# A change to a kernel

A Trainium2 kernel in raw Bass. Each change is traced through the code before it is run; then its result is given, and at the end why.

## The inputs

The reference program's inputs, by name, type and shape:

~~~text
x: float32 [4, 256, 128]
ctx_768: float32 [4, 512, 96]
L0_xattn_Wq: float32 [128, 512]
L0_xattn_Wk: float32 [96, 512]
L0_xattn_Wv: float32 [96, 512]
L0_xattn_Wo: float32 [512, 128]
L0_xattn_bo: float32 [128]
L0_ffn_w1: float32 [128, 512]
L0_ffn_b1: float32 [512]
L0_ffn_w2: float32 [512, 128]
L0_ffn_b2: float32 [128]
L1_xattn_Wq: float32 [128, 128]
L1_xattn_bq: float32 [128]
L1_xattn_Wk: float32 [96, 128]
L1_xattn_bk: float32 [128]
L1_xattn_Wv: float32 [96, 128]
L1_xattn_bv: float32 [128]
L1_xattn_W1: float32 [128, 256]
L1_xattn_b1: float32 [256]
L1_xattn_W2: float32 [256, 128]
L1_xattn_b2: float32 [128]
L1_ffn_Wg: float32 [128, 8]
L1_ffn_W1: float32 [8, 128, 512]
L1_ffn_W2: float32 [8, 512, 128]
L1_ffn_W3: float32 [8, 128, 512]
~~~

## The kernel

This version passes the check below. Parts that the changes do not touch are left out, as marked.

~~~python
from contextlib import ExitStack
import concourse.bass as bass
from concourse import mybir
ALU = mybir.AluOpType
ACT = mybir.ActivationFunctionType
F32 = mybir.dt.float32
F16 = mybir.dt.float16
I32 = mybir.dt.int32
AX_X = mybir.AxisListType.X
P = 128
B = 4
S = 256
T = 2
C = 512
CD = 96
KT = C // P
# ... lines 17 to 19 left out
FF = 4
# ... lines 21 to 26 left out
SEL0 = 64
SEL1 = 96
VW = DH1 + 1
# ... lines 30 to 35 stand in the diff
        "ident": 3.46, "down0": 0.76, "q1_ln": 5.19, "q1_xn": 5.34, "q1_xT": 1.66, "q1": 9.34, "k1": 2.61,
        "bounce": 9.52, "sT": 0.08, "oT": (4.08, 0.82), "aT": (3.6, 0.93), "y0": (3.23, 1.35), "v0": (4.7, 1.22),
        "k0": (-3.25, 0.76), "q0_ln": -6.62, "q0_xn": -1.88, "q0_xT": -0.3, "q0": (0.99, 0.95), "v1": 0.3,
        "zeros": -0.77, "wipe": -3.06, "init": (1.9, 2.63), "stack": 2.57, "rows": 3.42},
# ... lines 40 to 48 left out
SHIFTED = {
# ... lines 50 to 117 left out
    (7, 'send'): 24.75, (7, 'shares'): 16.74, (7, 'slope'): 9.45, (7, 'split'): (-0.51, 1.6), (7, 'stack'): 4.54,
    (7, 'stage'): (1.81, 1.72), (7, 'up0'): (-2.99, 0.88), (7, 'v1'): 0.87, (7, 'y0'): (-2.38, 1.92),
    (7, 'y1'): 9.74}
REST = [(0.12, 'oT1', 3, 0), (0.72, 'oT1', 3, 1), (1.17, 'aT1', 3), (1.4, 'h1', 3), (1.55, 'y1', 3),
# ... lines 122 to 129 stand in the diff
        heads = H0 if it < B else H1
        if place >= heads:
            it, place = it + 1, place - heads
        placed.append((it, place, len(placed), step))
# ... lines 134 to 145 left out
    for it in range(2 * B):
# ... lines 147 to 149 left out
        def step(name, *what, n=0):
            place = SHIFTED.get((it, name), at[name])
# ... lines 152 to 220 left out
        if it == 2 * B - 2:
# ... lines 222 to 226 left out
            for q in range(GROUPS):
                step("gT", "gT", 0, q, n=q)
    order = [what for _, _, _, what in sorted(placed)]
    placed = []
    for k in range(2 * SLOTS):
# ... lines 232 to 238 stand in the diff
                ("xT", "q1", b), ("q1", b), ("y1", b), ("ln", "ex", b), ("xn", "ex", b), ("xT", "ex", b), ("logits", b)]
        at = [order.index(what) for what in turn]
        assert at == sorted(at), turn
    return order
# ... lines 243 to 248 left out
def tokens(put, b, n):
# ... lines 250 to 253 left out
def build(nc, t, out):
    ctx = ExitStack()
    with ctx:
        def sb(name, shape, dt=F32):
            return ctx.enter_context(nc.sbuf_tensor(name, shape, dt))
        def sem(name):
            return ctx.enter_context(nc.semaphore(name))
        def sems(name, n):
            return [sem(f"{name}{i}") for i in range(n)]
        ident = sb("ident", [P, P])
        x_sb = sb("x_sb", [P, B * T, P])
        cT = sb("cT", [CD, 2, B * C], F16)
# ... lines 266 to 291 left out
        qS = sb("qS", [P, 2, H1, S], F16)
        kx = sb("kx", [P, 2, M0, C], F16)
        qx = sb("qx", [P, 2, M0, S], F16)
        v0 = sb("v0", [P, 2, KT, H0 * DH0])
        VR = VW * H1 + 32 - VW
        v1 = v0[:, 0, :, :].rearrange("p k n -> p (k n)")[:, 0:2 * KT * VR].rearrange("p (b k n) -> p b k n", b=2, k=KT)
        stage = v0[:, 1, 0:2, :]
        probs = sb("probs", [P, 8, KT * S])
        raw = probs[:, 0:2, :].rearrange("p a b -> p (a b)")[:, 0:B * KT * CD].rearrange("p (c d) -> p c d", d=CD)
        wc_in = probs[0:CD, 2:4, :].rearrange("p a b -> p (a b)")[:, 0:2 * H0 * DH0 + 2 * P]
        xn = sb("xn", [P, 2, T, P])
        xT = sb("xT", [P, 2, S])
        late = kS[:, 0, :, :].rearrange("p h n -> p (h n)").bitcast(F32)
        room = kx[:, :, :, :].rearrange("p s m n -> p (s m n)").bitcast(F32)
        at = [0]
        def part(n, dt=F32):
            n = -(-n * (2 if dt is F16 else 4) // 4)
            at[0] += n
            v = room[:, at[0] - n:at[0]]
            return v if dt is F32 else v.bitcast(dt)
        xe = qx[:, :, :, :].rearrange("p s m n -> p (s m n)").bitcast(F32).rearrange("p (t n) -> p t n", n=P)
# ... lines 313 to 327 left out
        lg = part(9 * NT * E).rearrange("p (i t e) -> p i t e", i=9, t=NT)
        mask = part(NT * E, F16).rearrange("p (t e) -> p t e", e=E)
        tiles_of = part(4 * E).rearrange("p (i e) -> p i e", e=E)
        turn = part(SLOTS)
# ... lines 332 to 344 stand in the diff
        fixed = [v.rearrange("p (i n) -> p i n", n=FF * S) for v in (
            kS[:, 1, :, :].rearrange("p h n -> p (h n)").bitcast(F32), region[:, 16384:24576].bitcast(F32))]
        warm_in = qx[:, 0, 0:2, :].rearrange("p m n -> p (m n)")
        psums = sb("psums", [P, 4, S])
        mrow = sb("mrow", [4, S], F16)
        sg = probs[:, 0, :].rearrange("p (a b) -> p a b", a=2)
        hp = probs[:, 1, :].rearrange("p (a b) -> p a b", a=2)
# ... lines 352 to 365 stand in the diff
        ld_wk0, ld_w0, ld_wc, ld_w1, ld_w2 = (sem(f"ld_{n}") for n in ("wk0", "w0", "wc", "w1", "w2"))
        wc_hi, wc_split, c_hi = sem("wc_hi"), sem("wc_split"), sem("c_hi")
        ld_stage = sems("ld_stage", 2)
        stage_free = sem("stage_free")
        stack_copied = sem("stack_copied")
        warm_set = sem("warm_set")
        const_pe, zero_kb, stack_init = sem("const_pe"), sem("zero_kb"), sem("stack_init")
        misc_full = sems("misc_full", 4)
        misc_free = sems("misc_free", 4)
        ln_var, ln_rstd, ln_xn = sem("ln_var"), sem("ln_rstd"), sem("ln_xn")
        k_hi, q_hi = sem("k_hi"), sem("q_hi")
        kA_landed, qA_landed = sems("kA_landed", 2), sems("qA_landed", 2)
        kB_landed, qB_landed = sem("kB_landed"), sem("qB_landed")
        kS_landed, qS_landed = sems("kS_landed", 2), sems("qS_landed", 2)
        k_bounced, q_bounced = sem("k_bounced"), sem("q_bounced")
        rows_set = sem("rows_set")
        sc_full, sc_free = sems("sc_full", 2), sems("sc_free", 2)
        sums_set = sem("sums_set")
        av_done, o_free = sem("av_done"), sem("o_free")
        f0b1_set, breaks, nodes, hidden = sem("f0b1_set"), sem("breaks"), sem("nodes"), sem("hidden")
        gate_dif, gate_exp, ex_kept = sem("gate_dif"), sem("gate_exp"), sem("ex_kept")
        mask_set, slots_set, experts_set = sem("mask_set"), sem("slots_set"), sem("experts_set")
        zeroed, sent, taken_hi = sem("zeroed"), sem("sent"), sem("taken_hi")
        ld_taken = sems("ld_taken", GROUPS)
        gu_full, sg_done, hp_done, hT_full, hh_done, hl_done = (sem(n) for n in ("gu_full", "sg_done", "hp_done", "hT_full", "hh_done", "hl_done"))
# ... lines 391 to 396 stand in the diff
        order = schedule()
        norms = [tuple(at) for kind, *at in order if kind == "ln"]
        misc = {}
        ring = {"short": False, 0: 0, 1: 0, 2: 0, 3: 0}
        def misc_take(pe, key):
            bank = len(misc) % 4 if not ring["short"] else 2 + len(misc) % 2
            ring[bank] += 1
            use = ring[bank]
            if use > 1:
                pe.wait_ge(misc_free[bank], use - 1)
            misc[key] = (bank, use)
            return p_misc[:, bank, :], misc_full[bank]
        def misc_wait(eng, key):
            bank, use = misc[key]
            eng.wait_ge(misc_full[bank], use)
            return p_misc[:, bank, :], misc_free[bank]
        def misc_done(eng, key):
# ... lines 414 to 419 stand in the diff
            return b * 2 + g if layer == 0 else B * 2 + b * 4 + g
        @block.tensor
        def _(pe):
            def transposes(key, parts):
                ps, full = misc_take(pe, key)
                at = 0
                for src in parts:
                    k, m = src.shape
                    last = pe.transpose(ps[0:m, at:at + k], src, ident[0:k, 0:k])
                    at += k
                last.then_inc(full, 1)
            def context(b):
# ... lines 432 to 436 left out
            def warm(n):
# ... lines 438 to 440 left out
            def keys0(b, m):
# ... lines 442 to 445 left out
                ps, full = misc_take(pe, ("k0", b, m))
                for i, (ws, cs) in enumerate(((0, 0), (1, 0), (0, 1))):
                    last = pe.matmul(ps, wc[:, ws, m * P:(m + 1) * P], cT[:, cs, b * C:(b + 1) * C], start=(i == 0), stop=(i == 2))
                last.then_inc(full, 1)
            def values0(b, kt):
                if b == 0 and kt == 0:
                    pe.wait_ge(wc_split, 2)
                ps, full = misc_take(pe, ("v0", b, kt))
                for i, (cs, ws) in enumerate(((0, 0), (0, 1), (1, 0))):
                    last = pe.matmul(ps, cT[:, cs, b * C + kt * P:b * C + (kt + 1) * P], wc[:, ws, H0 * DH0:2 * H0 * DH0],
                                     start=(i == 0), stop=(i == 2))
                last.then_inc(full, 1)
# ... lines 458 to 464 stand in the diff
                    pe.wait_ge(ld_w0, 16)
                misc_done(pe, ("xT", "q0", b))
                ps, full = misc_take(pe, ("q0", b, i))
# ... lines 468 to 470 left out
                last.then_inc(full, 1)
            def maxima(layer, b, h):
# ... lines 473 to 483 left out
                for i in range(T):
                    ps, full = misc_take(pe, ("max", layer, b, h, i))
                    pe.matmul(ps, q[:, i * P:(i + 1) * P], k, start=True, stop=True).then_inc(full, 1)
            def rows(layer, b, g):
# ... lines 488 to 491 left out
            def scores(layer, b, h):
# ... lines 493 to 552 left out
            def project0(b, i):
# ... lines 554 to 556 left out
                ps, full = misc_take(pe, ("y0", b, i))
# ... lines 558 to 560 left out
            def up0(b, i):
                n = norms.index(("f", b))
                misc_done(pe, ("xT", "f", b))
                ps, full = misc_take(pe, ("h0", b, i))
# ... lines 565 to 568 left out
            def down0(b):
                pe.wait_ge(hidden, b + 1)
                ps, full = misc_take(pe, ("z0", b))
# ... lines 572 to 576 left out
                last.then_inc(full, 1)
            def keys1(b):
                if b == 0:
                    pe.wait_ge(ld_w2, 16 * 9)
                ps, full = misc_take(pe, ("k1", b))
# ... lines 582 to 584 left out
                last.then_inc(full, 1)
            def values1(b):
                ps, full = misc_take(pe, ("v1", b))
# ... lines 588 to 592 left out
                last.then_inc(full, 1)
            def queries1(b):
                n = norms.index(("q1", b))
                misc_done(pe, ("xT", "q1", b))
                ps, full = misc_take(pe, ("q1", b))
                pe.matmul(ps[:, 0:S], wq1[:, :], xT[:, n % 2, :], start=True, stop=True).then_inc(full, 1)
# ... lines 599 to 606 left out
            def up1(b):
                misc_done(pe, ("aT1", b))
                ps, full = misc_take(pe, ("h1", b))
                for f in range(2):
                    last = pe.matmul(ps[:, f * S:(f + 1) * S], f1w1[:, f * P:(f + 1) * P], aT[:, 0:S], start=True, stop=True)
                last.then_inc(full, 1)
            def down1(b):
                misc_done(pe, ("h1", b))
                ps, full = misc_take(pe, ("y1", b))
# ... lines 616 to 619 left out
                last.then_inc(full, 1)
            def logits(b):
                n = norms.index(("ex", b))
                misc_done(pe, ("xT", "ex", b))
                ps, full = misc_take(pe, ("logits", b))
                for i in range(T):
                    last = pe.matmul(ps[:, i * E:(i + 1) * E], xT[:, n % 2, i * P:(i + 1) * P], wg[:, :], start=True, stop=True)
                last.then_inc(full, 1)
            def count(half):
                pe.wait_ge(mask_set, half + 1)
                if half == 0:
                    pe.wait_ge(consts_set, 1)
                ps, full = misc_take(pe, ("count", half))
                pe.matmul(ps[:, 0:NT * E], before[:, :], mask[:, :, :].rearrange("p i e -> p (i e)"), start=True, stop=False)
                for i in range(NT - 1):
                    n = NT - 1 - i
                    pe.matmul(ps[:, (i + 1) * E:NT * E], all_ones[:, :], mask[:, i, :].unsqueeze(1).broadcast_to([P, n, E]),
                              start=False, stop=(i == NT - 2))
                for i in range(NT):
                    last = pe.matmul(ps[:, NT * E:NT * E + E], all_ones[:, :], mask[:, i, :], start=(i == 0), stop=(i == NT - 1))
# ... lines 640 to 646 stand in the diff
                    pe.wait_ge(experts_set, half + 1)
                misc_done(pe, ("gT", half, j // 4))
                chosen[k] = pe.value_load(expert_id[0:1, half, j:j + 1], min_val=0, max_val=E - 1)
# ... lines 650 to 663 left out
            def hidden_t(k):
# ... lines 665 to 672 left out
            def down(k):
                pe.wait_ge(hl_done, k + 1)
                ps, full = misc_take(pe, ("ym", k))
                for f in range(FF):
                    w = ew2[:, bass.ds(chosen[k], 1), f, :, :].rearrange("p e s n -> p (e s n)")
                    pe.matmul(ps[:, 0:2 * P], hh[:, k % 2, 0, f * P:(f + 1) * P], w, start=(f == 0), stop=False)
                for f in range(FF):
                    w = ew2[:, bass.ds(chosen[k], 1), f, 0, :].rearrange("p e n -> p (e n)")
# ... lines 681 to 687 stand in the diff
            for kind, *at in order:
                if kind in steps:
                    steps[kind](*at)
        @block.vector
        def _(dve):
            chain = [0]
            def link(ins):
                chain[0] += 1
                ins.then_inc(dve_chain, 1)
                dve.wait_ge(dve_chain, chain[0])
            def norm(kind, b):
# ... lines 699 to 708 left out
            def normed(kind, b):
                n = norms.index((kind, b))
                dve.wait_ge(ln_rstd, n + 1)
                if n >= 2:
                    misc_done(dve, ("xT", *norms[n - 2]))
# ... lines 714 to 720 stand in the diff
            def split_w(n):
                cols = slice(0, H0 * DH0) if n == 0 else slice(H0 * DH0, None)
                dve.wait_ge(wc_hi, n + 1)
                dve.tensor_tensor(wc[:, 1, cols], wc_in[:, cols], wc[:, 0, cols], ALU.subtract).then_inc(wc_split, 1)
            def context(b):
                dve.wait_ge(c_hi, b + 1)
                ps, free = misc_wait(dve, ("cT", b))
                cols = slice(b * C, (b + 1) * C)
                dve.tensor_tensor(cT[:, 1, cols], ps[0:CD, :], cT[:, 0, cols], ALU.subtract).then_inc(free, 1)
            def keys0(b, m):
                dve.wait_ge(k_hi, b * M0 + m + 1)
                ps, free = misc_wait(dve, ("k0", b, m))
                dve.tensor_tensor(kx[:, 1, m, :], ps, kx[:, 0, m, :], ALU.subtract).then_inc(free, 1)
            def queries0(b, i):
                dve.wait_ge(q_hi, b * 2 + i + 1)
                ps, free = misc_wait(dve, ("q0", b, i))
                dve.tensor_tensor(qx[:, 1, 2 * i:2 * i + 2, :].rearrange("p m n -> p (m n)"), ps,
                                  qx[:, 0, 2 * i:2 * i + 2, :].rearrange("p m n -> p (m n)"), ALU.subtract).then_inc(free, 1)
            def maxima(layer, b, h):
                for i in range(T):
                    ps, free = misc_wait(dve, ("max", layer, b, h, i))
                    dve.tensor_reduce(mx[:, b % 2, i, h:h + 1], ps, AX_X, ALU.max).then_inc(free, 1)
            def init(n):
# ... lines 744 to 747 left out
            def rows(layer, b, g):
                heads = slice(4 * g, 4 * g + 4)
                dst = qB[SEL0:SEL0 + 4, b % 2, heads, :] if layer == 0 else qS[SEL1:SEL1 + 4, b % 2, heads, :]
                misc_done(dve, ("rows", layer, b, g))
                dve.tensor_copy(dst, mrow[:, :].unsqueeze(1).broadcast_to([4, 4, S])).then_inc(rows_set, 1)
                dve.wait_ge(rows_set, group_number(layer, b, g) + 1)
            def sums_t(b):
                ps, free = misc_wait(dve, ("sT", b))
                dve.reciprocal(rden[:, :, 0:H0], ps.rearrange("p (i h r) -> p i h r", i=T, r=32)[:, :, :, 0]).then_inc(free, 1)
                misc_done(dve, ("sT", b))
            def heads_t(b, i):
                ps, free = misc_wait(dve, ("oT", b, i))
                dve.tensor_tensor(a0[:, :].rearrange("p (h d) -> p h d", h=H0), ps.rearrange("p (h d) -> p h d", h=H0),
                                  rden[:, i, 0:H0].unsqueeze(2).broadcast_to([P, H0, DH0]), ALU.mult).then_inc(free, 1)
            def add_to_x(b, key, bias, tiles=slice(0, T)):
                ps, free = misc_wait(dve, key)
                n = tiles.stop - tiles.start
                tokens, biased = x_sb[:, b * T:(b + 1) * T, :][:, tiles, :], ytmp[:, tiles, :]
                dve.tensor_tensor(biased, ps[:, 0:n * P].rearrange("p (a b) -> p a b", a=n),
                                  bias.unsqueeze(1).broadcast_to([P, n, P]), ALU.add).then_inc(free, 1)
                misc_done(dve, key)
                link(dve.tensor_tensor(tokens, tokens, biased, ALU.add))
            def project0(b, i):
                if b == 0 and i == 0:
                    dve.wait_ge(ld_w1, 16 * 6)
                    dve.tensor_scalar(f0b1x[:, :], f0b1[:, :], FIX, None, ALU.mult).then_inc(f0b1_set, 1)
# ... lines 774 to 779 left out
            def floor(b):
                N, F, G, Y1 = (fixed[b // 2][:, i, :] for i in range(4))
                link(dve.tensor_scalar(G, N, -(STEP - 1) / 2, BREAK, ALU.add, ALU.add))
                dve.scalar_tensor_tensor(F, G, BREAK, N, ALU.subtract, ALU.subtract).then_inc(breaks, 1)
# ... lines 784 to 796 left out
            def add0(b):
                ps, free = misc_wait(dve, ("z0", b))
# ... lines 799 to 805 left out
            def keys1(b):
                dve.wait_ge(k_hi, B * M0 + b + 1)
                ps, free = misc_wait(dve, ("k1", b))
                dve.scalar_tensor_tensor(kx[:, 1, 0, :], ps, bk1[:, 0:1], kx[:, 0, 0, :], ALU.add, ALU.subtract).then_inc(free, 1)
            def values1(b):
                ps, free = misc_wait(dve, ("v1", b))
# ... lines 812 to 818 left out
            def queries1(b):
                dve.wait_ge(q_hi, 2 * B + b + 1)
                ps, free = misc_wait(dve, ("q1", b))
                dve.scalar_tensor_tensor(qx[:, 1, 0, :], ps[:, 0:S], bq1[:, 0:1], qx[:, 0, 0, :], ALU.add, ALU.subtract).then_inc(free, 1)
            def heads_t1(b, i):
                ps, free = misc_wait(dve, ("oT1", b, i))
                cols = ps.rearrange("p (h r) -> p h r", r=32)
                link(dve.reciprocal(rden[:, i, :], cols[:, :, DH1]))
                dve.tensor_tensor(a0[:, i * P:(i + 1) * P].rearrange("p (h d) -> p h d", h=H1), cols[:, :, 0:DH1],
                                  rden[:, i, :].unsqueeze(2).broadcast_to([P, H1, DH1]), ALU.mult).then_inc(free, 1)
            def add1(b):
                add_to_x(b, ("y1", b), f1b2[:, :])
            def logits(b):
                ps, free = misc_wait(dve, ("logits", b))
# ... lines 833 to 835 left out
                dve.tensor_copy(lg[:, 0, b * T:(b + 1) * T, :], ps[:, 0:T * E].rearrange("p (t e) -> p t e", t=T)).then_inc(free, 1)
            def route(half):
# ... lines 838 to 840 left out
                def wide(v):
                    return v.unsqueeze(2).broadcast_to([P, NT, E])
                link(dve.tensor_reduce(top, logit, AX_X, ALU.max))
                dve.tensor_tensor(dif, logit, wide(top), ALU.subtract).then_inc(gate_dif, 1)
            def shares(half):
                ex, prob = (lg[:, i, :, :] for i in (2, 3))
# ... lines 847 to 866 left out
            def best(half):
# ... lines 868 to 874 left out
            def place(half):
                tiles, first, end, part = (tiles_of[:, i, :] for i in range(4))
                pos, slotted, this, other = (lg[:, i, :, :] for i in (6, 7, 8, 1))
                high, both = slot[:, 1, :], slot[:, 2, :]
                def wide(v):
                    return v.unsqueeze(2).broadcast_to([P, NT, E])
                if half == 0:
                    dve.wait_ge(consts_set, 1)
                ps, free = misc_wait(dve, ("count", half))
# ... lines 884 to 887 left out
                dve.scalar_tensor_tensor(pos, first.unsqueeze(1).broadcast_to([P, NT, E]), float(P),
                                         ps[:, 0:NT * E].rearrange("p (i e) -> p i e", i=NT), ALU.mult, ALU.add).then_inc(free, 1)
                misc_done(dve, ("count", half))
                link(dve.scalar_tensor_tensor(slotted, pos, 1.0, mask[:, :, :], ALU.add, ALU.mult))
# ... lines 892 to 897 stand in the diff
                                       end.unsqueeze(1).broadcast_to([P, SLOTS, E]), ALU.is_ge))
                link(dve.tensor_reduce(expert[:, :], past[:, :, :], AX_X, ALU.add))
                dve.tensor_scalar(expert_id[:, half, :], expert[:, :], E - 1.0, None, ALU.min).then_inc(experts_set, 1)
                link(dve.tensor_tensor(this, slotted, wide(high), ALU.is_equal))
                link(dve.tensor_tensor(this, this, comb[:, :, :], ALU.mult))
                link(dve.tensor_tensor(other, comb[:, :, :], this, ALU.subtract))
                dve.tensor_reduce(share[:, half, 0, :], other, AX_X, ALU.add)
                link(dve.tensor_reduce(share[:, half, 1, :], this, AX_X, ALU.add))
            def taken_t(half, q):
                dve.wait_ge(taken_hi, half * GROUPS + q + 1)
# ... lines 908 to 913 stand in the diff
                    dve.wait_ge(hT_full, k - 1)
                dve.tensor_tensor(hp[:, k % 2, :], sg[:, k % 2, :], p_sc[:, k % 2, :], ALU.mult).then_inc(hp_done, 1)
            def low(k):
                dve.wait_ge(hh_done, k + 1)
# ... lines 918 to 937 stand in the diff
        @block.scalar
        def _(act):
            def copy_out(dst, key, src=lambda ps: ps):
                ps, free = misc_wait(act, key)
                act.copy(dst, src(ps)).then_inc(free, 1)
# ... lines 943 to 952 left out
            def context(b):
                ps, _free = misc_wait(act, ("cT", b))
                act.copy(cT[:, 0, b * C:(b + 1) * C], ps[0:CD, :]).then_inc(c_hi, 1)
            def keys0(b, m):
                if b and m == 0:
                    stacked(act, b)
                ps, _free = misc_wait(act, ("k0", b, m))
                act.copy(kx[:, 0, m, :], ps).then_inc(k_hi, 1)
            def values0(b, kt):
                copy_out(v0[:, b % 2, kt, :], ("v0", b, kt))
            def xt(kind, b):
                n = norms.index((kind, b))
                copy_out(xT[:, n % 2, :], ("xT", kind, b), lambda ps: ps[:, 0:S])
            def queries0(b, i):
                if b and i == 0:
                    stacked(act, b)
                ps, _free = misc_wait(act, ("q0", b, i))
                act.copy(qx[:, 0, 2 * i:2 * i + 2, :].rearrange("p m n -> p (m n)"), ps).then_inc(q_hi, 1)
            def rows(layer, b, g):
# ... lines 972 to 998 left out
            def up0(b, i):
                if b == 0 and i == 0:
                    act.wait_ge(f0b1_set, 1)
                ps, free = misc_wait(act, ("h0", b, i))
# ... lines 1003 to 1028 left out
            def up1(b):
                ps, free = misc_wait(act, ("h1", b))
# ... lines 1031 to 1035 left out
            def taken_t(half, q):
# ... lines 1037 to 1048 left out
            def high(k):
                act.wait_ge(hT_full, k + 1)
                if k >= 2:
                    misc_wait(act, ("ym", k - 2))
                act.copy(hh[:, k % 2, 0, :], p_o[:, k % 2, :]).then_inc(hh_done, 1)
            def result(k):
                ps, _free = misc_wait(act, ("ym", k))
# ... lines 1056 to 1058 left out
            steps = {"split_w": split_w, "cT": context, "k0": keys0, "v0": values0, "xT": xt, "q0": queries0, "rows": rows, "sc": softmax, "av": outputs,
# ... lines 1060 to 1065 left out
        def _(pool):
            chain = [0]
            def link(ins):
                chain[0] += 1
                ins.then_inc(pool_chain, 1)
                pool.wait_ge(pool_chain, chain[0])
            def norm(kind, b):
# ... lines 1073 to 1080 left out
            def init(n):
# ... lines 1082 to 1100 left out
            def sums(b, h):
# ... lines 1102 to 1107 left out
                tiles = [probs[:, h % 8, kt * S:(kt + 1) * S] for kt in range(KT)]
                link(pool.tensor_tensor(psums[:, h % 4, :], tiles[0], tiles[1], ALU.add))
                link(pool.tensor_tensor(psums[:, h % 4, :], psums[:, h % 4, :], tiles[2], ALU.add))
                pool.tensor_tensor(psums[:, h % 4, :], psums[:, h % 4, :], tiles[3], ALU.add).then_inc(sums_set, 1)
                pool.wait_ge(sums_set, u + 1)
            def send(half):
# ... lines 1114 to 1135 stand in the diff
                link(pool.memset(before[:, :], 1.0))
                pool.affine_select(out=before[:, :], in_=before[:, :], compare_op=ALU.is_gt, fill=0.0, base=0,
                                   pattern=[[1, P]], channel_multiplier=-1)
                for j in range(SLOTS):
                    last = pool.memset(turn[:, j:j + 1], float(j))
                last.then_inc(consts_set, 1)
            def split(c):
                w, e = (c % 2, c // 2) if c < 2 * E else (2, c - 2 * E)
                pool.wait_ge(ld_stage[c % 2], 16 * (c // 2 + 1))
                if w < 2:
                    high, low, whole = ew[w][:, e, 0, :], ew[w][:, e, 1, :], stage[:, c % 2, :]
                else:
                    high, low, whole = ew2[:, e, :, 0, :], ew2[:, e, :, 1, :], stage[:, c % 2, :].rearrange("p (f n) -> p f n", f=FF)
                link(pool.tensor_copy(high, whole))
                pool.tensor_tensor(low, whole, high, ALU.subtract).then_inc(stage_free, 1)
# ... lines 1151 to 1154 left out
            pool.sem_inc(const_pe, 1)
            link(pool.memset(mhalf[:, :], -0.5))
            link(pool.memset(node_bias[:, 0:1], -BREAK / FIX))
# ... lines 1158 to 1164 stand in the diff
        @block.sync
        def _(sp):
            def row(v):
# ... lines 1168 to 1180 left out
            def stack0(b):
                def part(dst, src, i, low, landed):
                    sp.dma_start(dst[:, b % 2, i::2, :], src[64 * i:64 * i + 64, low, :, :]).then_inc(landed, 16)
# ... lines 1184 to 1198 left out
            def bounce(b):
# ... lines 1200 to 1204 left out
            def stack1(b):
# ... lines 1206 to 1209 left out
                for i in range(2):
                    heads = slice(8 * i, 8 * i + 8)
                    for scr, dst, landed in ((dk, kS, kS_landed), (dq, qS, qS_landed)):
                        if dst is qS and i == 0:
                            sp.wait_ge(q_bounced, 32 * (b + 1))
                            if b == 1:
                                sp.wait_ge(zeroed, 32)
                        view = scr[b].rearrange("s (d h) n -> (s d) h n", h=H1)
                        sp.dma_start(dst[0:3 * DH1, b % 2, heads, :], view[:, heads, :]).then_inc(landed[i], 16)
            def zeros():
# ... lines 1220 to 1223 left out
            def stage_in(c):
# ... lines 1225 to 1231 left out
                dst = stage[:, c % 2, :]
                if w == 2:
                    dst = dst.rearrange("p (f d) -> p f d", f=FF)
                sp.dma_start(dst, experts[w][e]).then_inc(ld_stage[c % 2], 16)
            def fetch(half):
                sp.wait_ge(sent, 16 * 2 * NT * (half + 1))
                if half == 0:
                    sp.wait_ge(sc_full[1], head_number(1, B - 1, 0))
                for q in range(GROUPS):
# ... lines 1241 to 1258 stand in the diff
                sp.dma_start(wo0[:, :, :], t["L0_xattn_Wo"].rearrange("(m p) n -> p m n", p=P)).then_inc(ld_w1, 16)
                sp.dma_start(f0w1[:, :], t["L0_ffn_w1"]).then_inc(ld_w1, 16)
                sp.dma_start(f0w2[:, :, :], t["L0_ffn_w2"].rearrange("(m p) n -> p m n", p=P)).then_inc(ld_w1, 16)
# ... lines 1262 to 1264 left out
                for dst, src in ((wq1, "L1_xattn_Wq"), (f1w1, "L1_xattn_W1"),
                                 (wg, "L1_ffn_Wg"), (f1b1, "L1_xattn_b1"), (bq1, "L1_xattn_bq"), (bk1, "L1_xattn_bk")):
                    sp.dma_start(dst[:, :], t[src]).then_inc(ld_w2, 16)
# ... lines 1268 to 1274 stand in the diff
            sp.wait_ge(stored, 16 * B * T)
_INS = ['x', 'ctx_768', 'L0_xattn_Wq', 'L0_xattn_Wk', 'L0_xattn_Wv', 'L0_xattn_Wo', 'L0_xattn_bo', 'L0_ffn_w1', 'L0_ffn_b1',
        'L0_ffn_w2', 'L0_ffn_b2', 'L1_xattn_Wq', 'L1_xattn_bq', 'L1_xattn_Wk', 'L1_xattn_bk', 'L1_xattn_Wv', 'L1_xattn_bv',
        'L1_xattn_W1', 'L1_xattn_b1', 'L1_xattn_W2', 'L1_xattn_b2', 'L1_ffn_Wg', 'L1_ffn_W1', 'L1_ffn_W2', 'L1_ffn_W3']
def kernel(**inputs):
# ... lines 1280 to 1285 left out
    for name in _INS:
# ... lines 1287 to 1289 left out
        if name in ("L1_xattn_Wq", "L1_xattn_bq", "L1_xattn_Wk", "L1_xattn_bk"):
            axis = 0 if a.shape[1] == 1 else 1
# ... lines 1292 to 1299 left out
~~~

## The check

Each version is built for the chip and then run in the instruction-level simulator with its race detector on. The run must end, and the outputs must be finite and agree with the reference within bounds. A version can fail by a data race, a semaphore race, a deadlock, NaN or inf, wrong values, a read of memory that it has not written, or a refusal by the build. The simulator fills memory that was never written with NaN and refuses most reads of bytes that still belong to an earlier tile. The race detector takes semaphore waits and drains, with what follows from them, as order. Queue order serves between TensorE's matmuls and transposes, except in the row-tile case below; on another engine it does not order a compute instruction's write after an earlier compute instruction's read, whatever the distance. It also counts as data races, when nothing orders them, two engines on one PSUM bank and 32-partition quadrant, reads included; two matmuls from different row tiles of one tiling mode into one bank and quadrant; and two Pool instructions in which different Q7 cores both read or both write the same 16 partitions, the cores being counted from each operand's start partition. A wait on an engine's compute instruction covers its earlier compute instructions. Most reads of SBUF or PSUM bytes last written under another tensor's name are refused, padding included.

## Change 1, to the kernel above

~~~diff
--- before.py
+++ after.py
@@ -30,6 +30,7 @@
 NT = B * T // 2
 SLOTS = 2 * NT + E - 1
 GROUPS = -(-SLOTS // 4)
+WIDE = P + 2
 PLACES = {
     0: {"max": (1.86, 0.79), "sum": -0.41, "av": (3.3, 0.77), "f_ln": -2.84, "f_xn": -2.17, "f_xT": 4.05,
         "up0": (1.6, 0.1), "round": 7.85, "floor": 1.73, "nodes": -2.0, "slope": 6.04, "interp": 1.03,
@@ -122,8 +123,8 @@
         (1.93, 'ln', 'ex', 3), (2.05, 'xn', 'ex', 3), (3.06, 'xT', 'ex', 3), (3.27, 'logits', 3),
         (3.29, 'route', 1), (3.51, 'shares', 1), (3.63, 'compare', 1), (3.68, 'rank', 1), (4.61, 'best', 1),
         (4.79, 'count', 1), (4.84, 'place', 1), (5.44, 'send', 1), (8.85, 'fetch', 1), (13.62, 'gT', 1, 0),
-        (13.86, 'gT', 1, 1), (17.72, 'gT', 1, 2), (18.76, 'gT', 1, 3), (19.42, 'pick', 0), (20.61, 'mix', 0, 0),
-        (21.99, 'mix', 0, 1), (26.65, 'mix', 0, 2), (31.47, 'mix', 0, 3)]
+        (13.86, 'gT', 1, 1), (17.72, 'gT', 1, 2), (18.76, 'gT', 1, 3), (17.5, 'pick', 0), (19.7, 'pick', 1), (21.7, 'pick', 2),
+        (23.7, 'pick', 3), (20.9, 'mix', 0, 0), (22.9, 'mix', 0, 1), (24.9, 'mix', 0, 2), (26.9, 'mix', 0, 3), (0.3, 'numbers'), (19.55, 'dest')]
 def schedule():
     placed = []
     def put(it, place, *step):
@@ -232,7 +233,7 @@
         placed += [(k, ("gu", k)), (k + 1.3, ("hT", k)), (k + 2.6, ("dn", k))]
     placed += [(at, tuple(what)) for at, *what in REST]
     order += [what for at, what in sorted(placed, key=lambda step: step[0])]
-    order += [("pick", 1)] + [("mix", 1, i) for i in range(NT)]
+    order += [("back",)] + [("mix", 1, i) for i in range(NT)]
     for b in range(B):
         turn = [("y0", b, 1), ("ln", "f", b), ("xn", "f", b), ("xT", "f", b), ("up0", b, 0), ("up0", b, 1), ("round", b), ("floor", b),
                 ("nodes", b), ("slope", b), ("interp", b), ("ident", b), ("down0", b), ("ln", "q1", b), ("xn", "q1", b),
@@ -332,13 +333,18 @@
         past = part(SLOTS * E).rearrange("p (t e) -> p t e", e=E)
         expert = part(SLOTS)
         slot = part(3 * NT).rearrange("p (i t) -> p i t", i=3)
-        taken, takenT0 = late[:, 0:SLOTS * P], late[:, SLOTS * P:2 * SLOTS * P].bitcast(F16)
-        taken = taken.rearrange("p (t n) -> p t n", n=P)
+        taken, takenT0 = late[:, 0:SLOTS * WIDE], late[:, SLOTS * WIDE:SLOTS * (WIDE + P)].bitcast(F16)
+        taken = taken.rearrange("p (t n) -> p t n", n=WIDE)
         before = part(P, F16)
         all_ones = part(P, F16)
         expert_id = part(2 * SLOTS).bitcast(I32).rearrange("p (i t) -> p i t", i=2)
         slot_id = part(4 * NT).bitcast(I32).rearrange("p (h s t) -> p h s t", h=2, s=2)
         share = part(4 * NT).rearrange("p (h s t) -> p h s t", h=2, s=2)
+        rows1 = part(NT * WIDE).rearrange("p (t n) -> p t n", n=WIDE)
+        slot_number, is_first = part(SLOTS), part(SLOTS)
+        dest = part(SLOTS).bitcast(I32)
+        def expert_rows(i):
+            return xe[:, i, :] if i < NT else rows1[:, i - NT, 0:P]
         gs = sb("gs", [P, 4, NT])
         tri = sb("tri", [P, E, E])
         comb = sb("comb", [P, NT, E])
@@ -352,14 +358,16 @@
         hh = probs[:, 2, :].bitcast(F16).rearrange("p (b s n) -> p b s n", b=2, s=2)
         y_low = probs[:, 3, 0:2 * P].rearrange("p (b n) -> p b n", b=2)
         y_sb = probs[:, 3, 2 * P:6 * P].rearrange("p (b n) -> p b n", b=4)
-        picks = [probs[:, i, :].rearrange("p (s i n) -> p s i n", s=2, i=NT) for i in (4, 7)]
+        picks = [probs[:, 4, :].rearrange("p (s i n) -> p s i n", s=2, i=NT),
+                 probs[:, 7, :].rearrange("p (i s n) -> p s i n", s=2, i=NT)]
         takenT = [v.rearrange("p (s n) -> p s n", s=2)
                   for v in (takenT0, probs[:, 5:7, :].rearrange("p i n -> p (i n)")[:, 0:SLOTS * P].bitcast(F16))]
         p_sc = ctx.enter_context(nc.psum_tensor("p_sc", [P, 2, 512], F32))
         p_o = ctx.enter_context(nc.psum_tensor("p_o", [P, 2, 512], F32))
         p_misc = ctx.enter_context(nc.psum_tensor("p_misc", [P, 4, 512], F32))
-        d_in = [nc.dram_tensor(f"slots_in{i}", (SLOTS * P, P), F32).ap() for i in range(2)]
-        d_out = [nc.dram_tensor(f"slots_out{i}", (SLOTS * P, P), F32).ap() for i in range(2)]
+        d_in = [nc.dram_tensor(f"slots_in{i}", (SLOTS * P, (P, WIDE)[i]), F32).ap() for i in range(2)]
+        d_out = nc.dram_tensor("slots_out", (SLOTS * P, P), F32).ap()
+        d_rows = nc.dram_tensor("token_rows", (2 + 2 * NT * P, P), F32).ap()
         dk = nc.dram_tensor("k_scratch", (B, 3, P, C), F16).ap()
         dq = nc.dram_tensor("q_scratch", (B, 3, P, S), F16).ap()
         ld_x, ld_c = sems("ld_x", 2), sems("ld_c", 2)
@@ -391,6 +399,8 @@
         y_half, y_set = sem("y_half"), sem("y_set")
         y_kept, picked = sems("y_kept", 4), sems("picked", NT)
         consts_set = sem("consts_set")
+        dest_set, y_back = sem("dest_set"), sems("y_back", NT)
+        y_sent = sems("y_sent", 4)
         mixed = sem("mixed")
         dve_chain, pool_chain = sem("dve_chain"), sem("pool_chain")
         stored = sem("stored")
@@ -414,6 +424,8 @@
             bank, use = misc[key]
             eng.wait_ge(misc_free[bank], use)
         block = ctx.enter_context(nc.Block())
+        def sent_of(k):
+            return (k - SLOTS) // 4 + 1
         def head_number(layer, b, h):
             return b * H0 + h if layer == 0 else B * H0 + b * H1 + h
         def group_number(layer, b, g):
@@ -458,7 +470,7 @@
             def xt(kind, b):
                 n = norms.index((kind, b))
                 pe.wait_ge(ln_xn, n + 1)
-                transposes(("xT", kind, b), [xn[:, n % 2, i, :] if kind != "ex" else xe[:, b * T + i, :] for i in range(T)])
+                transposes(("xT", kind, b), [xn[:, n % 2, i, :] if kind != "ex" else expert_rows(b * T + i) for i in range(T)])
             def queries0(b, i):
                 n = norms.index(("q0", b))
                 if b == 0 and i == 0:
@@ -640,7 +652,11 @@
                 last.then_inc(full, 1)
             def taken_t(half, q):
                 pe.wait_ge(ld_taken[q], 16 * (half + 1))
-                transposes(("gT", half, q), [taken[:, t, :] for t in range(4 * q, min(4 * q + 4, SLOTS))])
+                transposes(("gT", half, q), [taken[:, t, 0:P] for t in range(4 * q, min(4 * q + 4, SLOTS))])
+            def numbers():
+                pe.wait_ge(consts_set, 1)
+                ps, full = misc_take(pe, ("numbers",))
+                pe.matmul(ps[:, 0:SLOTS], before[:, :], all_ones[:, 0:SLOTS], start=True, stop=True).then_inc(full, 1)
             def gate_up(k):
                 half, j = k // SLOTS, k % SLOTS
                 if j == 0:
@@ -681,7 +697,7 @@
                     last = pe.matmul(ps[:, 0:P], hh[:, k % 2, 1, f * P:(f + 1) * P], w, start=False, stop=(f == FF - 1))
                 last.then_inc(full, 1)
             chosen = {}
-            steps = {"count": count, "gT": taken_t, "hT": hidden_t, "warm": warm, "cT": context, "k0": keys0, "v0": values0, "xT": xt, "q0": queries0, "max": maxima, "rows": rows, "sc": scores,
+            steps = {"count": count, "numbers": numbers, "gT": taken_t, "hT": hidden_t, "warm": warm, "cT": context, "k0": keys0, "v0": values0, "xT": xt, "q0": queries0, "max": maxima, "rows": rows, "sc": scores,
                      "av": attend, "sT": sums_t, "oT": heads_t, "aT": heads_back, "y0": project0, "up0": up0, "down0": down0,
                      "k1": keys1, "v1": values1, "q1": queries1, "oT1": heads_t1, "aT1": heads_back1, "h1": up1, "y1": down1,
                      "logits": logits, "gu": gate_up, "dn": down}
@@ -714,7 +730,7 @@
                 if kind == "ex" and b == 0:
                     dve.wait_ge(q_bounced, 32 * B)
                 for i in range(T):
-                    dst = xn[:, n % 2, i, :] if kind != "ex" else xe[:, b * T + i, :]
+                    dst = xn[:, n % 2, i, :] if kind != "ex" else expert_rows(b * T + i)
                     last = dve.tensor_scalar(dst, x_sb[:, b * T + i, :], meanvar[:, n % 2, i, 0:1],
                                              rstd[:, n % 2, i:i + 1], ALU.subtract, ALU.mult)
                 last.then_inc(ln_xn, 1)
@@ -892,6 +908,8 @@
                 dve.tensor_reduce(high, slotted, AX_X, ALU.max)
                 link(dve.tensor_reduce(both, slotted, AX_X, ALU.add))
                 link(dve.tensor_tensor(slot[:, 0, :], both, high, ALU.subtract))
+                if half == 1:
+                    dve.tensor_scalar(rows1[:, :, P + 1], slot[:, 0, :], 1.0, None, ALU.subtract)
                 dve.tensor_scalar(slot_id[:, half, :, :], slot[:, 0:2, :], 1.0, None, ALU.subtract).then_inc(slots_set, 1)
                 link(dve.tensor_tensor(end, first, tiles, ALU.add))
                 link(dve.tensor_tensor(past[:, :, :], turn[:, :].unsqueeze(2).broadcast_to([P, SLOTS, E]),
@@ -908,6 +926,18 @@
                 ps, free = misc_wait(dve, ("gT", half, q))
                 at = slice(4 * q * P, min(4 * q + 4, SLOTS) * P)
                 dve.tensor_tensor(takenT[half][:, 1, at], ps[:, 0:at.stop - at.start], takenT[half][:, 0, at], ALU.subtract).then_inc(free, 1)
+            def numbers():
+                dve.wait_ge(consts_set, 1)
+                ps, free = misc_wait(dve, ("numbers",))
+                link(dve.scalar_tensor_tensor(rows1[:, :, P], turn[:, 0:NT], float(P), ps[:, 0:NT], ALU.mult, ALU.add))
+                dve.tensor_scalar(rows1[:, :, P], rows1[:, :, P], 2.0, 2.0, ALU.mult, ALU.add)
+                dve.scalar_tensor_tensor(slot_number[:, :], turn[:, :], float(P), ps[:, 0:SLOTS], ALU.mult, ALU.add).then_inc(free, 1)
+                misc_done(dve, ("numbers",))
+            def destinations():
+                for q in range(GROUPS):
+                    dve.wait_ge(ld_taken[q], 16 * 2)
+                link(dve.tensor_tensor(is_first[:, :], taken[:, :, P + 1], slot_number[:, :], ALU.is_equal))
+                dve.tensor_tensor(dest[:, :], taken[:, :, P], is_first[:, :], ALU.add).then_inc(dest_set, 1)
             def product(k):
                 dve.wait_ge(sg_done, k + 1)
                 if k >= 2:
@@ -918,20 +948,29 @@
                 dve.tensor_tensor(hh[:, k % 2, 1, :], p_o[:, k % 2, :], hh[:, k % 2, 0, :], ALU.subtract).then_inc(hl_done, 1)
             def result(k):
                 dve.wait_ge(y_half, k + 1)
-                if k >= 4:
+                if 4 <= k < SLOTS + 4:
                     dve.wait_ge(y_kept[k % 4], 16 * (k // 4))
+                elif k >= 4:
+                    dve.wait_ge(y_sent[k % 4], 16 * sent_of(k - 4))
                 ps, free = misc_wait(dve, ("ym", k))
                 dve.tensor_tensor(y_sb[:, k % 4, :], ps[:, 0:P], y_low[:, k % 2, :], ALU.add).then_inc(free, 1)
             def mix(half, i):
-                dve.wait_ge(picked[i], 16 * 2 * (half + 1))
+                if half == 0:
+                    dve.wait_ge(picked[i], 16 * 2)
+                else:
+                    dve.wait_ge(y_back[i], 16)
                 tokens = x_sb[:, half * NT + i, :]
-                link(dve.scalar_tensor_tensor(tokens, picks[half][:, 0, i, :], share[:, half, 0, i:i + 1], tokens, ALU.mult, ALU.add))
-                dve.scalar_tensor_tensor(tokens, picks[half][:, 1, i, :], share[:, half, 1, i:i + 1], tokens, ALU.mult, ALU.add).then_inc(mixed, 1)
+                for s in range(2):
+                    rows = picks[half][:, s if half == 0 else 1 - s, i, :]
+                    last = dve.scalar_tensor_tensor(tokens, rows, share[:, half, s, i:i + 1], tokens, ALU.mult, ALU.add)
+                    if s == 0:
+                        link(last)
+                last.then_inc(mixed, 1)
             dve.memset(warm_in.bitcast(F32), 0.0).then_inc(warm_set, 1)
             steps = {"split_w": split_w, "cT": context, "ln": norm, "xn": normed, "k0": keys0, "q0": queries0, "init": init, "max": maxima, "rows": rows, "sT": sums_t, "oT": heads_t,
                      "y0": project0, "round": rounded, "floor": floor, "slope": slope, "interp": interp, "ident": identity, "down0": add0,
                      "k1": keys1, "v1": values1, "q1": queries1, "oT1": heads_t1, "y1": add1, "logits": logits, "route": route, "shares": shares, "compare": compare, "rank": rank,
-                     "best": best, "place": place, "gT": taken_t, "gu": product, "hT": low, "dn": result, "mix": mix}
+                     "best": best, "place": place, "numbers": numbers, "dest": destinations, "gT": taken_t, "gu": product, "hT": low, "dn": result, "mix": mix}
             for kind, *at in order:
                 if kind in steps:
                     steps[kind](*at)
@@ -1114,22 +1153,32 @@
                 pool.wait_ge(slots_set, half + 1)
                 if half == 0:
                     pool.wait_ge(zeroed, 32)
+                rows = xe[:, 0:NT, :] if half == 0 else rows1
                 for i in range(NT):
                     if half or i:
                         pool.wait_ge(sent, 16 * 2 * (half * NT + i))
                     for s in range(2):
                         pool.indirect_dma_start(d_in[half], bass.IndirectOffsetOnAxis(ap=slot_id[:, half, s, i:i + 1], axis=0),
-                                                xe[:, half * NT + i, :], None).then_inc(sent, 16)
-            def pick(half):
-                last = SLOTS * (half + 1)
+                                                rows[:, i, :], None).then_inc(sent, 16)
+            def pick(i):
                 for s in range(4):
-                    pool.wait_ge(y_kept[s], 16 * ((last + 3 - s) // 4))
-                for i in range(NT):
-                    if half == 0 and i:
-                        pool.wait_ge(picked[i - 1], 16 * 2)
-                    for s in range(2):
-                        pool.indirect_dma_start(picks[half][:, s, i, :], None, d_out[half],
-                                                bass.IndirectOffsetOnAxis(ap=slot_id[:, half, s, i:i + 1], axis=0)).then_inc(picked[i], 16)
+                    pool.wait_ge(y_kept[s], 16 * ((SLOTS + 3 - s) // 4))
+                if i:
+                    pool.wait_ge(picked[i - 1], 16 * 2)
+                for s in range(2):
+                    pool.indirect_dma_start(picks[0][:, s, i, :], None, d_out,
+                                            bass.IndirectOffsetOnAxis(ap=slot_id[:, 0, s, i:i + 1], axis=0)).then_inc(picked[i], 16)
+            def to_tokens(k):
+                if k < SLOTS:
+                    return
+                misc_done(pool, ("ym", k))
+                if k == SLOTS:
+                    pool.wait_ge(dest_set, 1)
+                elif (k - SLOTS) % 2:
+                    for j in range(max(k - 2, SLOTS), k):
+                        pool.wait_ge(y_sent[j % 4], 16 * sent_of(j))
+                pool.indirect_dma_start(d_rows, bass.IndirectOffsetOnAxis(ap=dest[:, k - SLOTS:k - SLOTS + 1], axis=0),
+                                        y_sb[:, k % 4, :], None).then_inc(y_sent[k % 4], 16)
             def consts():
                 pool.wait_ge(k_bounced, 32 * B)
                 pool.memset(all_ones[:, :], 1.0)
@@ -1158,7 +1207,7 @@
             link(pool.memset(node_bias[:, 1:2], (STEP - BREAK) / FIX))
             link(pool.memset(ones[:, :], 1.0))
             pool.sem_inc(const_pe, 1)
-            steps = {"ln": norm, "sum": sums, "init": init, "send": send, "consts": consts, "pick": pick, "split": split}
+            steps = {"ln": norm, "sum": sums, "init": init, "send": send, "consts": consts, "pick": pick, "dn": to_tokens, "split": split}
             for kind, *at in order:
                 if kind in steps:
                     steps[kind](*at)
@@ -1241,18 +1290,27 @@
                     if half == 1:
                         misc_done(sp, ("gT", 0, q))
                     tiles = slice(4 * q, min(4 * q + 4, SLOTS))
-                    sp.dma_start(taken[:, tiles, :], d_in[half].rearrange("(t p) n -> p t n", p=P)[:, tiles, :]).then_inc(ld_taken[q], 16)
+                    sp.dma_start(taken[:, tiles, 0:(P, WIDE)[half]],
+                                 d_in[half].rearrange("(t p) n -> p t n", p=P)[:, tiles, :]).then_inc(ld_taken[q], 16)
             def keep(k):
+                if k >= SLOTS:
+                    return
                 misc_done(sp, ("ym", k))
-                sp.dma_start(d_out[k // SLOTS].rearrange("(t p) n -> p t n", p=P)[:, k % SLOTS, :], y_sb[:, k % 4, :]).then_inc(y_kept[k % 4], 16)
+                sp.dma_start(d_out.rearrange("(t p) n -> p t n", p=P)[:, k, :], y_sb[:, k % 4, :]).then_inc(y_kept[k % 4], 16)
+            def back():
+                for k in range(2 * SLOTS - 4, 2 * SLOTS):
+                    sp.wait_ge(y_sent[k % 4], 16 * sent_of(k))
+                for i in range(NT):
+                    sp.dma_start(picks[1][:, :, i, :], d_rows[2 + 2 * P * i:2 + 2 * P * (i + 1), :].rearrange("(p s) n -> p s n", s=2)).then_inc(y_back[i], 16)
             def store(half, i):
                 sp.wait_ge(mixed, half * NT + i + 1)
                 sp.dma_start(out.rearrange("b (i p) d -> p (b i) d", p=P)[:, half * NT + i, :], x_sb[:, half * NT + i, :]).then_inc(stored, 16)
             def wipe():
                 sp.wait_ge(stack_init, 4)
-                for half in range(2):
-                    sp.dma_start(d_in[half].rearrange("(t p) n -> p t n", p=P),
-                                 qS[:, 1, 0:SLOTS, :].bitcast(F32)).then_inc(zeroed, 16)
+                none = qS[:, 1, :, :].rearrange("p h n -> p (h n)").bitcast(F32)
+                for rows, wide in ((d_in[0], P), (d_in[1], WIDE)):
+                    sp.dma_start(rows.rearrange("(t p) n -> p t n", p=P),
+                                 none[:, 0:SLOTS * wide].rearrange("p (t n) -> p t n", n=wide)).then_inc(zeroed, 16)
             def rest_of_weights(n):
                 if n != 1:
                     return
@@ -1268,7 +1326,7 @@
                 sp.dma_start(f1w2[:, :, :], t["L1_xattn_W2"].rearrange("(m p) n -> p m n", p=P)).then_inc(ld_w2, 16)
                 sp.dma_start(bv1[:, :], row(t["L1_xattn_bv"])).then_inc(ld_w2, 16)
                 sp.dma_start(f1b2[:, :], row(t["L1_xattn_b2"])).then_inc(ld_w2, 16)
-            steps = {"stack0": stack0, "zeros": zeros, "bounce": bounce, "stack1": stack1, "stage": stage_in, "init": rest_of_weights, "wipe": wipe, "fetch": fetch, "dn": keep, "mix": store}
+            steps = {"stack0": stack0, "zeros": zeros, "bounce": bounce, "stack1": stack1, "stage": stage_in, "init": rest_of_weights, "wipe": wipe, "fetch": fetch, "dn": keep, "back": back, "mix": store}
             for kind, *at in order:
                 if kind in steps:
                     steps[kind](*at)
~~~

### Trace

1. The diff in order.
   - `WIDE = P + 2`: row width 130.
   - `REST` and `order`: four `pick` steps, `numbers` at 0.3, `dest` at 19.55, `back` before `mix 1`.
   - `taken` widened to 130 per tile; `takenT0` moved up in `late`.
   - New `rows1`, `slot_number`, `is_first`, `dest` in `room`.
   - `picks[1]` relaid; `d_in[1]` is 130 wide; one `d_out`; new `d_rows` of 2 + 2·NT·P rows.
   - New semaphores `dest_set`, `y_back`, `y_sent`.
   - PE: `expert_rows`, `numbers`. DVE: `rows1` columns P and P+1, `destinations`, new waits in `result` and `mix`.
   - Pool: `pick(i)`, scatters in `to_tokens`. SP: `fetch` widths, `keep` for the first half only, `back`, `wipe`.

2. Sizes. NT = 4·2/2 = 4. `gT` runs q = 0..3, so GROUPS is 4. E is in an omitted line; E = 8 fits and gives SLOTS = 15. `late` is one `kS` slot; the heads `8*i..8*i+8` for i = 0, 1 give H1 = 16, so it holds 16·512/2 = 4096 floats. `taken` plus `takenT0` need 15·(130+128) = 3870, which fits. `wipe` reads 15·130 = 1950 of the 16·256/2 = 2048 floats of `qS[:, 1]`. That reaches into head 15, which the old slice did not read; the `init` lines that zero it are left out. The parts of `room` that are printed sum to about 1250 of 2048 floats (M0 = 4); lines 313 to 327 are left out.

3. `numbers`. `before[p, j]` is 1 where j > p, so the product with ones gives j in partition j. DVE waits for `misc_full` of that bank, and PE waits `consts_set`. Column P becomes 2·(128i + p) + 2. The in-place second step follows a `link`, so its read is ordered. `slot_number` is 128t + p. The last instruction increments `free` once, matching the single `misc_take`. Closed.

4. Does `send(1)` read complete rows? Columns 0..127 come from `normed("ex", 2)` and `normed("ex", 3)`, column P from `numbers` at 0.3, and column P+1 from `place(1)`, just before the instruction that increments `slots_set`. `pool.wait_ge(slots_set, half + 1)` covers these earlier DVE instructions. Whether the first `rows1` write for b = 2 follows the last bounce of `kx` rests on omitted lines of `logits`, which already write `lg` in the same room.

5. `dest` values. A filled slot has taken[P] = 2·token + 2 and taken[P+1] equal to the lower slot number. Thus the lower slot gets 2·token + 3 and the higher 2·token + 2. The largest is 2·511 + 3 = 1025, the last of 1026 rows, so bounds hold. In `mix`, s = 0 reads `picks[1][:, 1]`, the lower slot, with `share[:, 1, 0]`, which `place` makes from `other`. The pairing is right. Empty slots carry the zeros of `wipe`, so their destination is row 0, or row 1 for slot 0.

6. Counts of `y_kept` and `y_sent`. For k = 15, `y_kept[3]` must reach 48: keeps 3, 7, 11. For k = 18, `y_kept[2]` must reach 64: keeps 2, 6, 10, 14. For k = 19, `sent_of(15)` = 1 on `y_sent[3]`. For k = 29, `sent_of(25)` = 3 on `y_sent[1]`: 17, 21, 25. `back` waits 3 for k = 26, and 4 for 27, 28 and 29, which is every scatter. `pick` waits 64, 64, 64, 48. The counts agree, and each increment follows the wait on the previous use of its semaphore, so no ambiguous increment appears.

7. Deadlock. Pool reaches `to_tokens(15)` at 17.6 and waits `dest_set`, which DVE gives at 19.55. Before that DVE needs results up to k = 16, which wait only `y_kept`. Result 19 at 21.6 needs scatter 15, which is released by then. `mix(0, 0)` at 20.9 needs `pick(0)` at 17.5, ahead of the blocked scatter. `pick(1)` at 19.7 sits after scatter 17, which needs result 17 at 19.6, and `mix(0, 1)` is at 22.9. `pick(3)` at 23.7 sits after scatter 21 and before `mix(0, 3)` at 26.9. No cycle shows.

8. Are the scatters to `d_rows` ordered with one another? The wait is `elif (k - SLOTS) % 2:` over `range(max(k - 2, SLOTS), k)`. Number scatters n = k − 15. Scatter 1 waits for 0; scatter 2 waits for nothing in `d_rows`; scatter 3 waits for 1 and 2; scatter 13 waits for 11 and 12; scatter 14 waits for none. So pairs (1,2), (3,4) up to (13,14) can overlap. Scatter 14 does wait `misc_done(pool, ("ym", 29))`, but the DVE result 29 waits `y_sent` only for k = 25, which is scatter 10. Nothing makes scatter 13 complete first. The Trainium skill's DMA page states that DMAs through one engine or queue are not ordered in their writes; only the completion semaphore orders them.

9. Do the paired scatters share bytes? Half 1 has 512 tokens and 1024 assignments over 15·128 = 1920 slots, so 896 slots are empty. Used tiles are the sum of ceil(n_e/128) over eight experts. With 13 or fewer used tiles, tiles 13 and 14 are wholly empty. Every entry of `dest` for both is then 0, and both write row 0 of `d_rows`. Partly filled last tiles of neighbouring experts give the same collision in earlier pairs, for instance (1,2). Avoiding every collision needs at most one padded tile per pair, with nearly maximal tile use; ordinary routing does not give that.

10. Does the old pattern excuse it? `send` also leaves two scatters in flight, on `d_in`. Those two name the two slots of each token, which are distinct, and no slot is shared, so their rows are disjoint. The new pair lacks that property because of the shared dump row. The values do not suffer: `back` starts at row 2 and never reads rows 0 and 1. The overlap is still two unordered writes to one DRAM row.

11. Remaining places. `picks[1]` is written by SP after all of `y_sent`, which follows ACT, PE and Pool work on the earlier `probs`. `y_back[i]` is one DMA of 16, matching `mix`. `y_sb` reuse is guarded by `y_sent`. Operands are SBUF or PSUM on DVE and SBUF on Pool, with `dest` an int32 column as `slot_id` is; these are legal as far as printed.

12. Weighing. Counts, bounds, values and slot pairing hold. The fault met first is the unordered pair of scatters to row 0, visible to a detector that follows actual rows; disjoint pairs in `send` would be accepted by such a detector. If indirect destinations are not resolved to rows, the version would pass. The forecast is a data race in DRAM on `d_rows`.

Verdict before the run: it fails with a data race (chance of passing: 42 in 100).

### Result

The version failed with a data race.

~~~text
RaceCondition: Single-core race (core 0)
WRITE(token_rows) without proper synchronization with prior op WRITE(token_rows) that updates y_sent0 to 48, but this WRITE only waited on y_sent0 >= 32. Both are SDMA packets (numbered per (queue, engine) ring, over the whole run, in the order their producers registered them): prior is packets on SWDGE queue 0 (qPoolDynamic) engines 0,1,2,3,4,5,6,7,8,9,10,11,12,13,14,15 (#33 on engine 0); current is packets on SWDGE queue 0 (qPoolDynamic) engines 9,10,11,12,13,14,15 (#34 on engine 0): the two DMAs spray these bytes over their engines differently (or the simulator does not know which engine mo [cut]
Prior Instruction I-8416 :  PL DMACopy out=[dt.float32@token_rows_set:[[128, 1026], [1, 128]]] in=[dt.float32@probs_set+3328:[[8192, 128], [1, 128]], dt.int32@kx_set+1759:[[2048, 128], [1, 1]], R[Pool_last_index_8414]] queue=qPoolDynamic mode=Copy oob_is_err=True cce_op=AluOpType.bypass single_packet=False ant_dge_precooked=False  update:S[y_sent0]+=16
Current Instruction I-8420 :  PL DMACopy out=[dt.float32@token_rows_set:[[128, 1026], [1, 128]]] in=[dt.float32@probs_set+3456:[[8192, 128], [1, 128]], dt.int32@kx_set+1760:[[2048, 128], [1, 1]], R[Pool_last_index_8418]] queue=qPoolDynamic mode=Copy oob_is_err=True cce_op=AluOpType.bypass single_packet=False ant_dge_precooked=False  update:S[y_sent1]+=16
~~~

## Trying a fix

Step 8 found it. Count 48 on y_sent0 is the prior scatter, k = 24 (scatter 9); the current one on y_sent1 is k = 25 (scatter 10), which knows only 32, from k = 20. Even-numbered scatters need a wait on their predecessor. The message is cut after the engines.

~~~diff
--- before.py
+++ after.py
@@ -1175,7 +1175,6 @@
                 if k == SLOTS:
                     pool.wait_ge(dest_set, 1)
-                elif (k - SLOTS) % 2:
-                    for j in range(max(k - 2, SLOTS), k):
-                        pool.wait_ge(y_sent[j % 4], 16 * sent_of(j))
+                else:
+                    pool.wait_ge(y_sent[(k - 1) % 4], 16 * sent_of(k - 1))
                 pool.indirect_dma_start(d_rows, bass.IndirectOffsetOnAxis(ap=dest[:, k - SLOTS:k - SLOTS + 1], axis=0),
                                         y_sb[:, k % 4, :], None).then_inc(y_sent[k % 4], 16)
~~~

Every scatter after the first now waits for the full count of the one before it, so all fifteen writes to token_rows form a chain; scatter 10 waits y_sent0 >= 48. Each awaited scatter stands earlier in Pool's own program, so no cycle arises, and no count changes. The remaining risk lies in what the stopped run did not reach: the last scatters, back, mix of the second half and the values. Chance of passing: 88 in 100.

The patched version passed the check.

The pass confirms that chaining the scatters to `token_rows` ends the race, and that nothing hidden behind it fails the check; the patched version was not run on a chip. The patch cures the overlap between scatters. It gives up the change's two scatters in flight, also for pairs whose rows happen to be disjoint. Empty slots within one scatter still name row 0 together, a row that `back` never reads.

## Why change 1 failed

The deciding rule is the one of the Trainium skill's DMA page: a write is ordered after an earlier DMA's write by a wait on the earlier one's full completion count, not by a shared queue. Before the change `keep` stored each tile to its own rows of `d_out`, so no two stores met.

Only the checker objects: `back` starts at row 2 of `d_rows`, so rows 0 and 1 are never read, and it waits for every scatter. A chip was not run.

The trace in hindsight. The forecast was right. Steps 8 and 9 decided it, and both hold: the reported pair is (9, 10), one of those that step 8 leaves unordered.

Step 2 took E = 8 and SLOTS = 15 as a guess; the message fits that without settling it, so the scatter numbers 9 and 10 rest on it. The message's `kx` rows of 2048 bear out M0 = 4. Steps 2 and 4 left the zeroing of head 15 and the `kx` reuse to omitted lines; the patched version passed without a change to either. Step 12 left open whether indirect destinations are resolved to rows. The pass of the patched version also bears out the claims on counts, deadlock and values, which the failing run stopped too early to test.

To carry over. When indirect scatters are left in flight together, check where unused entries of the index go: a shared dump row makes them overlapping writes unless waits on their completion order them, even if that row is never read.
